# A change to a kernel

A Trainium2 kernel in Tile. Each change is traced through the code before it is run; then its result is given, and at the end why.

## The inputs

From the reference program:

~~~python
kernel_name = 'mk_adj_resnorm_d4_adj_256_c5a1b3'
~~~

The reference program's inputs, by name, type and shape:

~~~text
x: float32 [3327, 256]
adj: float32 [3327, 3327]
L0_gnn_W: float32 [256, 512]
L1_gnn_gcn_w: float32 [256, 256]
L1_gnn_gcn_b: float32 [256]
L1_gnn_ln_g: float32 [256]
L1_gnn_ln_b: float32 [256]
L1_gnn_w_in: float32 [256, 1024]
L1_gnn_conv_w: float32 [512, 4]
L1_gnn_conv_b: float32 [512]
L1_gnn_w_xp: float32 [512, 48]
L1_gnn_w_dt: float32 [16, 512]
L1_gnn_b_dt: float32 [512]
L1_gnn_A_log: float32 [512, 16]
L1_gnn_D_skip: float32 [512]
L1_gnn_w_out: float32 [512, 256]
L2_gnn_W: float32 [256, 256]
L2_gnn_attn_src: float32 [1, 256]
L2_gnn_attn_dst: float32 [1, 256]
L3_gnn_W1: float32 [64, 256]
L3_gnn_W2: float32 [64, 64]
L3_gnn_W3: float32 [64, 256]
L3_gnn_U1: float32 [2, 256, 256]
L3_gnn_U2: float32 [2, 256, 256]
L3_gnn_ln_g: float32 [256]
L3_gnn_ln_b: float32 [256]
~~~

## The kernel

This version passes the check below. Parts that the changes do not touch are left out, as marked.

~~~python
import math
from contextlib import ExitStack, nullcontext
import concourse.bass as bass
import concourse.tile as tile
from concourse import mybir
from concourse.masks import make_identity
from concourse._compat import with_exitstack
F32 = mybir.dt.float32
BF16 = mybir.dt.bfloat16
I32 = mybir.dt.int32
AF = mybir.ActivationFunctionType
ALU = mybir.AluOpType
AX = mybir.AxisListType
PSUM = bass.MemoryType.PSUM
DRAM = bass.MemoryType.DRAM
P = 128
# ... lines 17 to 21 left out
WC = 512
DI = 512
NG = DI // P
DS = 16
# ... lines 26 to 38 left out
def gnn_kernel(ctx: ExitStack, tc: tile.TileContext, n: int, a: dict, out: bass.AP):
# ... lines 40 to 42 left out
    consts = ctx.enter_context(tc.tile_pool(name="consts", bufs=1))
    keep = ctx.enter_context(tc.tile_pool(name="keep", bufs=1))
    small = ctx.enter_context(tc.tile_pool(name="small", bufs=4))
# ... lines 46 to 53 left out
    def load(pool, name):
        t = pool.tile(list(a[name].shape), F32, name=name)
# ... lines 56 to 62 left out
    def rstd_of(dst, var):
        std = small.tile([P, var.shape[1]], F32, name="std")
        nc.scalar.activation(std, var, AF.Sqrt, bias=eps_t)
# ... lines 66 to 70 left out
    def standardize(dst, y, mean, rstd):
        nc.vector.tensor_scalar(dst, y, mean, rstd, op0=ALU.subtract, op1=ALU.mult)
# ... lines 73 to 78 left out
    def transposed(pool, psum, src, name):
        pt = psum.tile([P, D // P, P], F32, name="ps")
# ... lines 81 to 83 left out
        nc.scalar.copy(t, pt)
        return t
    def aggregate(atp, psum, it, rhs, cols, jh=JH, source=None):
# ... lines 87 to 91 left out
            at = atp.tile([P, jh, P], F32, name="at")
# ... lines 93 to 97 left out
    def attend(pool, psum, w, rhs):
        acc = psum.tile([P, D], F32, name="acc")
        for j0 in range(0, nt, 4):
            m = min(4, nt - j0)
            pt = psum.tile([P, 4, P], F32, name="ps")
# ... lines 103 to 105 left out
            nc.scalar.copy(wt[:, :m, :], pt[:, :m, :])
# ... lines 107 to 111 left out
    def projections(wpool, psum):
# ... lines 113 to 116 left out
        for k in range(2):
            pt = psum.tile([DA, P], F32, name="ps")
            nc.tensor.transpose(pt, w1[:, k, :], ident)
            wt = wpool.tile([DA, P], F32, name=f"w1t{k}")
            nc.scalar.copy(wt, pt)
            pw = psum.tile([P, DA], F32, name="ps")
            nc.tensor.matmul(pw, wt, w2, start=True, stop=True)
            for h in range(2):
                nc.scalar.copy(wkq[h][:, k, (1 - h) * DA:(2 - h) * DA], pw)
    with tc.tile_pool(name="l1b", bufs=1) as wpool, tc.tile_pool(name="l1at", bufs=2) as l1at:
        X0 = F[:, :, :D]
        with tc.tile_pool(name="l0", bufs=1) as pool, tc.tile_pool(name="l0w", bufs=2) as work, \
                tc.tile_pool(name="l0at", bufs=4) as atp, \
                tc.tile_pool(name="l0p", bufs=2, space=PSUM) as psum:
            xa = pool.tile([P, nt, D + 1], F32, name="xa")
            nc.vector.memset(xa[:, :, D:], 1.0)
            for it in range(nt):
                if it:
                    acc = aggregate(atp, psum, it, xa, D + 1)
                else:
                    acc = aggregate(atp, psum, it, xa, D + 1, J0, a["x"])
                    w0 = load(pool, "w0")
                xt = work.tile([P, D // P, P], F32, name="xt")
                nc.sync.dma_start(xt, a["xT"][:, :, it * P:(it + 1) * P])
                deg = small.tile([P, 1], F32, name="deg")
                nc.vector.tensor_scalar_add(deg, acc[:, D:D + 1], 1.0)
                nc.vector.reciprocal(rdeg[:, it:it + 1], deg)
                m = work.tile([P, D], F32, name="m")
                nc.vector.tensor_scalar_mul(m, acc[:, :D], rdeg[:, it:it + 1])
                mt = transposed(work, psum, m, "mt")
                po = psum.tile([P, D], F32, name="po")
                for k in range(4):
                    nc.tensor.matmul(po, xt[:, k, :] if k < 2 else mt[:, k - 2, :], w0[:, k, :],
                                     start=(k == 0), stop=(k == 3))
                y = work.tile([P, D], F32, name="y")
                nc.vector.tensor_add(y, po, xa[:, it, :D])
                layernorm(X0[:, it, :], y)
                if it == nt // 2:
                    projections(pool, psum)
# ... lines 156 to 162 stand in the diff
                return tmp.tile([P, NG, 3 + WC], F32, name="t")
            gw = load(wpool, "gcn_w")
            w_dt = wpool.tile([32 * (NG - 1) + DTR, P + D + P], F32, name="w_dt")
            gb, one = w_dt[0:1, P:P + D], w_dt[0:1, P + D:]
            nc.sync.dma_start(gb, bass.AP(tensor=a["gcn_b"].tensor, offset=a["gcn_b"].offset, ap=[[0, 1], [1, D]]))
            nc.vector.memset(one, 1.0)
            def by_channel(name):
                t = wpool.tile([P, D // P], F32, name=name)
                nc.sync.dma_start(t, bass.AP(tensor=a[name].tensor, offset=a[name].offset, ap=[[1, P], [P, D // P]]))
                return t
            g1, b1 = by_channel("ln1_g"), by_channel("ln1_b")
            w_in, conv_w, conv_b, b_dt, d_skip, w_out, A = (
                load(wpool, x) for x in ("w_in", "conv_w", "conv_b", "b_dt", "D_skip", "w_out", "A_log"))
            nc.scalar.activation(A, A, AF.Exp)
            nc.vector.tensor_scalar_mul(A, A, -1.0)
            carry = wpool.tile([P, DS, NG], F32, name="carry")
            nc.vector.memset(carry, 0.0)
            last = wpool.tile([P, NG, 3], F32, name="last")
            nc.vector.memset(last, 0.0)
            w_sp = wpool.tile([P, NG, 32 * (NG - 1) + DTR], F32, name="w_sp")
            nc.vector.memset(w_sp, 0.0)
            for g in range(NG):
                nc.sync.dma_start(w_dt[32 * g:32 * g + DTR, :P], a["w_dt"][:, g * P:(g + 1) * P])
                nc.sync.dma_start(w_sp[:, :, 32 * g:32 * g + DTR], a["w_xp"][:, :, :DTR])
            for k in range(2):
                nc.sync.dma_start(w_sp[:, :, 32 * k + DTR:32 * k + DTR + DS],
                                  a["w_xp"][:, :, DTR + k * DS:DTR + (k + 1) * DS])
            wg = wpool.tile([P, 2, D + 2], F32, name="wg")
            nc.sync.dma_start(wg[:, :, :D], a["gat_w"])
            for k, v in enumerate(("attn_src", "attn_dst")):
                r = scratch()[:, 0, :D]
                nc.sync.dma_start(r, bass.AP(tensor=a[v].tensor, offset=a[v].offset, ap=[[0, P], [1, D]]))
                for i in range(2):
                    scr = scratch()[:, 0, :D]
                    nc.vector.scalar_tensor_tensor(scr, wg[:, i, :D], 1.0, r, op0=ALU.mult, op1=ALU.mult,
                                                   accum_out=wg[:, i, D + k:D + k + 1])
            mhalf = wpool.tile([P, 4], F32, name="mhalf")
            nc.vector.memset(mhalf, -0.5)
            ends = []
            while not ends or ends[-1] < npad:
                prev = ends[-1] if ends else 0
                ends.append(min(npad, prev + min(WC, (len(ends) + 1) * P)))
# ... lines 205 to 210 stand in the diff
            def convolve():
                rest = []
                full = 0
                for it in range(nt):
                    cb = cpsum.tile([P, 2, D], F32, name="cb")
                    acc, tp = cb[:, 0, :], cb[:, 1, :]
                    for j in range(nt):
                        if j % JC == 0:
                            m = min(JC, nt - j)
                            at = l1at.tile([P, JC, P], F32, name="at")
                            nc.sync.dma_start(at[:, :m, :], a["adjT"][it][:, j:j + m, :])
                        nc.tensor.matmul(acc, at[:, j % JC, :], X0[:, j, :], start=(j == 0), stop=(j == nt - 1))
                        if j % JC == JC - 1:
                            if rest:
                                rest.pop(0)()
                            yield full
                    m = cwork.tile([P, D], F32, name="m")
                    nc.scalar.copy(m, acc)
                    if rest:
                        rest.pop(0)()
                    yield full
                    if rest:
                        rest.pop(0)()
                        full += 1
                    for k in range(2):
                        nc.tensor.transpose(tp[:, k * P:(k + 1) * P], m[:, k * P:(k + 1) * P], ident)
                    mt = cwork.tile([P, D], F32, name="m")
                    nc.scalar.copy(mt, tp)
# ... lines 239 to 241 left out
                    h = cwork.tile([P, D], F32, name="hn")
# ... lines 243 to 250 left out
                    def norm(h=h, rs=rs, nb=nb):
                        tc.keep_in_program_order(nc.scalar.activation(h, h, AF.Identity, scale=rs, bias=nb))
                    def turn(it=it, h=h):
                        c = next(x for x in range(nch) if it * P < ends[x])
                        i = it * P - starts[c]
                        if i == 0:
                            hTs[c] = ch.tile([P, D // P, WC], F32, name="hT")
                        pt = psum.tile([P, WC], F32, name="ps")
                        for k in range(2):
                            nc.tensor.transpose(pt[:, k * P:(k + 1) * P], h[:, k * P:(k + 1) * P], ident)
                        for k in range(2):
                            nc.scalar.activation(hTs[c][:, k, i:i + P], pt[:, k * P:(k + 1) * P], AF.Identity,
                                                 scale=g1[:, k:k + 1], bias=b1[:, k:k + 1])
                    rest = [measure, lambda: None, norm, turn]
                    while it == 0 and rest:
                        rest.pop(0)()
# ... lines 267 to 275 left out
            def pump(steps=1, tiles=0):
                nonlocal done
                while steps > 0 or done < min(tiles, nt):
                    t = next(stream, None)
                    if t is None:
                        return values()
                    done, steps = t, steps - 1
            def values():
# ... lines 284 to 288 left out
                pt = psum.tile([P, WC], F32, name="ps")
                for k in range(2):
                    nc.tensor.transpose(pt[:, k * P:(k + 1) * P], X[:, it, k * P:(k + 1) * P], ident)
                xt = cwork.tile([P, D], F32, name="m")
                nc.scalar.copy(xt, pt[:, :D])
                po = psum.tile([P, WC], F32, name="ps")
                for k in range(2):
                    nc.tensor.matmul(po[:, :D + 2], xt[:, k * P:(k + 1) * P], wg[:, k, :], start=(k == 0), stop=(k == 1))
                nc.scalar.copy(col[:, it, :], po[:, D:D + 2])
                g = F[:, it, D:]
                nc.scalar.activation(g, col[:, it, 0:1], AF.Exp, scale=0.2)
                nc.scalar.mul(F[:, it, :D], po[:, :D], g)
            def project(c, g, w):
                ps = psum.tile([P, WC], F32, name="ps")
                for k in range(2):
                    nc.tensor.matmul(ps[:, :w], w_in[:, k, g * P:(g + 1) * P], hTs[c][:, k, :w],
                                     start=(k == 0), stop=(k == 1))
                return ps[:, :w]
            def head(c):
                w = ends[c] - starts[c]
                xc = scratch()
                nc.gpsimd.tensor_copy(xc[:, :, :3], last)
                u = us[c] = ch.tile([P, NG, WC], F32, name="u", bufs=1)[:, :, :w]
                for g in range(NG + 1):
                    if g < NG:
                        nc.scalar.copy(xc[:, g, 3:3 + w], project(c, g, w))
                        nc.scalar.activation(u[:, g, :], xc[:, g, 0:w], AF.Identity, scale=conv_w[:, g, 0:1],
                                             bias=conv_b[:, g:g + 1])
# ... lines 317 to 329 stand in the diff
                                     start=(g == 0), stop=(g == NG - 1))
                left = scratch()[:w_sp.shape[2], 0, :w]
                nc.scalar.copy(left, ps[:w_sp.shape[2], :w])
                bc = rows_of[c] = l1d.tile([2, DS, w], F32, name=f"bc{c}")
                for k in range(2):
                    nc.sync.dma_start(bc[k], left[32 * k + DTR:32 * k + DTR + DS])
                yield None
                v, e = (scratch()[:, :, :w] for _ in range(2))
                for g0 in range(0, NG, 2):
                    pair = [psum.tile([P, WC], F32, name="ps") for _ in range(2)]
                    with tc.high_priority():
                        for g, ps in enumerate(pair, g0):
                            k = slice(32 * g, 32 * g + DTR)
                            nc.tensor.matmul(ps[:, :w], w_dt[k, :P], left[k], start=True, stop=True)
                    for g, ps in enumerate(pair, g0):
# ... lines 345 to 363 stand in the diff
            def gate_input(c, i):
                m = us[c].shape[2] // P
                if i == 0:
                    szs[c] = ch.tile([P, WC // P, DI], F32, name="sz", bufs=1)[:, :m, :]
                ps = psum.tile([P, DI], F32, name="ps")
                for k in range(2):
# ... lines 370 to 410 stand in the diff
                        nc.tensor.matmul(y[:, g * P:(g + 1) * P], h[:, g, i * P:(i + 1) * P], ident, is_transpose=True,
                                         start=(first and g == 0), stop=(last and g == NG - 1))
            def gate(c, ys):
                for i, y in enumerate(ys):
                    nc.vector.tensor_mul(szs[c][:, i, :], y, szs[c][:, i, :])
            def gated(c, i):
                pt = psum.tile([P, NG, P], F32, name="ps")
                for g in range(NG):
                    nc.tensor.transpose(pt[:, g, :], szs[c][:, i, g * P:(g + 1) * P], ident)
                gt = tmp.tile([P, NG, P], F32, name="gt", bufs=1)
                nc.scalar.copy(gt, pt)
                return gt
            def residual(c, i, gt):
                it = starts[c] // P + i
                po = psum.tile([P, WC], F32, name="ps")[:, :D]
                for g in range(NG):
                    nc.tensor.matmul(po, gt[:, g, :], w_out[:, g, :], start=(g == 0), stop=(g == NG - 1))
                nc.vector.tensor_add(X[:, it, :], X0[:, it, :], po)
            def back(c):
                m = szs[c].shape[1]
                mv = small.tile([P, WC // P, 2], F32, name="mvc")
                ahead = gated(c, 0)
                for i in range(m):
                    gt, ahead = ahead, gated(c, i + 1) if i + 1 < m else None
                    residual(c, i, gt)
                    stats(mv[:, i, :], X[:, starts[c] // P + i, :])
                rs = small.tile([P, WC // P], F32, name="rsc")
                power(rs[:, :m], mv[:, :m, 1])
                nb = small.tile([P, WC // P], F32, name="nbc")
                nc.gpsimd.tensor_tensor(nb[:, :m], mv[:, :m, 0], rs[:, :m], op=ALU.mult)
                nc.gpsimd.tensor_scalar(nb[:, :m], nb[:, :m], -1.0, None, op0=ALU.mult)
                yield
                for i in range(m):
                    it = starts[c] // P + i
                    x = nc.scalar.activation(X[:, it, :], X[:, it, :], AF.Identity, scale=rs[:, i:i + 1], bias=nb[:, i:i + 1])
                    if i == 0:
                        tc.keep_in_program_order(x)
                nonlocal ready
# ... lines 449 to 502 stand in the diff
            for i in range(m):
                it = starts[nch - 1] // P + i
                gt, ahead = ahead, gated(nch - 1, i + 1) if i + 1 < m else None
                residual(nch - 1, i, gt)
                mv = small.tile([P, 2], F32, name="mv")
                stats(mv, X[:, it, :])
                rs, nb = (small.tile([P, 1], F32, name=x) for x in ("rs", "nb"))
                power(rs, mv[:, 1:2])
                nc.gpsimd.tensor_scalar(nb, mv[:, 0:1], rs, -1.0, op0=ALU.mult, op1=ALU.mult)
                nc.scalar.activation(X[:, it, :], X[:, it, :], AF.Identity, scale=rs, bias=nb)
                while valued < ready:
                    values()
                ready = it + 1
            while valued < nt:
                values()
    half = nt // 2 * P
    nseg = npad // SEG
    with tc.tile_pool(name="l3", bufs=1) as pool, tc.tile_pool(name="l3d", bufs=1, space=DRAM) as dram:
        kT = [pool.tile([2 * DA, half], F32, name=f"kT{p}") for p in range(2)]
        qd = [dram.tile([nt, 2 * DA, P], F32, name=f"qd{p}") for p in range(2)]
        mhalf = pool.tile([P, 1], F32, name="mhalf")
        nc.vector.memset(mhalf, -0.5)
        def power(rs, mv):
            nc.gpsimd.tensor_scalar(rs, mv[:, 1:2], EPS, None, op0=ALU.add)
            nc.gpsimd.tensor_tensor(rs, rs, mhalf, op=ALU.pow)
        def key_and_query(work, ps, p, it, xt):
            h, j = divmod(it * P, half)
            for k in range(2):
                nc.tensor.matmul(ps, wkq[h][:, k, :], xt[:, k, :], start=(k == 0), stop=(k == 1))
            key, query = (slice(x * DA, (x + 1) * DA) for x in (h, 1 - h))
            nc.scalar.copy(kT[p][key, j:j + P], ps[key, :])
            q = work.tile([2 * DA, P], F32, name="q")
            nc.scalar.copy(q[query, :], ps[query, :])
            for x in (0, DA):
                nc.sync.dma_start(qd[p][it, x:x + DA, :], q[query, :])
        def layer2_any():
            with tc.tile_pool(name="l2", bufs=1) as pool, tc.tile_pool(name="l2w", bufs=2) as work, \
                    tc.tile_pool(name="l2p", bufs=3, space=PSUM) as psum:
# ... lines 541 to 546 left out
                for it in range(nt):
# ... lines 548 to 551 left out
                    nc.scalar.copy(H[:, it, :], po)
                    for k, v in enumerate((asr, ads)):
# ... lines 554 to 556 left out
                for j0 in range(0, nt, 4):
                    m = min(4, nt - j0)
                    pt = psum.tile([P, 4, P], F32, name="ps")
                    for j in range(m):
                        nc.tensor.transpose(pt[:, j, :], col[:, j0 + j, 0:1].to_broadcast([P, P]), ident)
                    nc.scalar.copy(src[:, j0 * P:(j0 + m) * P], pt[:, :m, :].rearrange("p a b -> p (a b)"))
                for it in range(nt):
# ... lines 564 to 569 left out
                    nc.scalar.activation(sn, src[:, :n], AF.Identity, bias=col[:, it, 1:2])
# ... lines 571 to 575 left out
                    nc.scalar.activation(sn, sn, AF.Exp, bias=neg)
# ... lines 577 to 585 left out
                    nc.scalar.activation(ex, ex, AF.Exp)
                    nc.vector.scalar_tensor_tensor(o, o, 0.0, X[:, it, :], op0=ALU.max, op1=ALU.add)
                    nc.vector.scalar_tensor_tensor(X[:, it, :], ex, -1.0, o, op0=ALU.add, op1=ALU.add)
# ... lines 589 to 594 left out
                    key_and_query(work, psum.tile([P, P], F32, name="ps"), 0, it, xt)
        with tc.tile_pool(name="l2c", bufs=1) as cpool:
            fit = cpool.tile([1, 1], I32, name="fit")
            ats = [cpool.tile([P, min(JH, nt - j0), P], F32, name=f"at{j0}") for j0 in range(0, nt, JH)]
            for k, at in enumerate(ats):
                nc.sync.dma_start(at, a["adjT"][0][:, k * JH:k * JH + at.shape[1], :])
            with tc.tile_pool(name="l2a", bufs=1) as wpool, \
                    tc.tile_pool(name="l2p", bufs=3, space=PSUM) as psum:
# ... lines 603 to 606 left out
                pm = psum.tile([2, P], F32, name="ps")
# ... lines 608 to 612 left out
                ps = psum.tile([1, 1], F32, name="ps")
# ... lines 614 to 618 left out
                nc.scalar.activation(q, col[:, :, 0], AF.Exp, scale=0.8)
                eps = cpool.tile([P, nt], F32, name="eps")
                nc.scalar.activation(eps, col[:, :, 1], AF.Exp, scale=-1.0)
                nc.vector.tensor_scalar_mul(eps, eps, 1e-8)
                r = cpool.tile([P, npad], F32, name="r")
                for j0 in range(0, nt, 4):
                    m = min(4, nt - j0)
                    pt = psum.tile([P, 4, P], F32, name="ps")
                    for j in range(m):
                        nc.tensor.transpose(pt[:, j, :], col[:, j0 + j, 1:2].to_broadcast([P, P]), ident)
                    nc.scalar.activation(r[:, j0 * P:(j0 + m) * P], pt[:, :m, :].rearrange("p a b -> p (a b)"),
                                         AF.Exp, scale=-0.8)
            def layer2():
                with tc.tile_pool(name="l2", bufs=1) as pool, tc.tile_pool(name="l2w", bufs=2) as work, \
                        tc.tile_pool(name="l2at", bufs=4) as atp, \
                        tc.tile_pool(name="l2p", bufs=3, space=PSUM) as psum:
                    def project(it):
                        xt = transposed(work, psum, X[:, it, :], "xt")
                        key_and_query(work, psum.tile([P, P], F32, name="ps"), 0, it, xt)
                    for it in range(nt):
                        acc = psum.tile([P, D + 1], F32, name="acc")
                        for j0 in range(0, nt, JH):
                            m = min(JH, nt - j0)
                            if it:
                                at = atp.tile([P, JH, P], F32, name="at")
# ... lines 644 to 647 left out
                            nc.vector.tensor_tensor(
                                w[:, :m, :], r[:, None, it * P:(it + 1) * P].to_broadcast([P, m, P]),
                                q[:, j0:j0 + m, None].to_broadcast([P, m, P]), op=ALU.max)
# ... lines 651 to 662 left out
                        nc.scalar.activation(ex, ex, AF.Exp)
                        o = work.tile([P, D], F32, name="o")
                        nc.scalar.activation(o, acc[:, :D], AF.Relu, scale=den)
                        nc.vector.scalar_tensor_tensor(o, ex, -1.0, o, op0=ALU.add, op1=ALU.add)
# ... lines 667 to 671 left out
                        nc.gpsimd.tensor_scalar(X[:, it, :], o, mv[:, 0:1], rs, op0=ALU.subtract, op1=ALU.mult)
# ... lines 673 to 681 left out
        for k, x in enumerate((-0.5, -1.0, 0.3, 1.5)):
# ... lines 683 to 689 left out
        if npad > n:
            nc.vector.reduce_sum(valid, ident[:, P - (npad - n):], axis=AX.X)
            nc.vector.tensor_scalar(valid, valid, -1.0, 1.0, op0=ALU.mult, op1=ALU.add)
# ... lines 693 to 697 left out
        here = tc.keep_in_program_order
        def in_order(op):
            return lambda *x, **k: tc.keep_in_program_order(op(*x, **k))
        def scores(work, psum, p, q, e):
            copy = in_order(nc.scalar.copy) if p else nc.scalar.copy
# ... lines 703 to 705 left out
            for c0 in range(0, half, KC):
                pl = psum.tile([P, 2, 512], F32, name="sc", bufs=1)
                ws = [min(KC, n - c0 - h * half) for h in range(2)]
                with tc.high_priority() if not p else nullcontext():
                    for h, w in enumerate(ws):
# ... lines 711 to 716 left out
                if ws[0] == ws[1]:
                    copy(halves[:, :, c0:c0 + ws[0]], pl[:, :, :ws[0]])
                else:
                    for h, w in enumerate(ws):
                        copy(halves[:, h, c0:c0 + w], pl[:, h, :w])
                yield
        def aggregated(atp, psum, it, rhs, each=J3):
# ... lines 724 to 726 left out
                at = atp.tile([P, J3, P], F32, name="at")
# ... lines 728 to 734 left out
        def diffused(work, atp, psum, p, it, out, each=J3):
# ... lines 736 to 738 left out
            if p:
                s = work.tile([P, D], F32, name="s")
                nc.sync.dma_start(s, sd[it])
                nc.gpsimd.tensor_tensor(t, t, s, op=ALU.add)
# ... lines 743 to 746 left out
            nc.vector.scalar_tensor_tensor(d, acc, rd, t, op0=ALU.mult, op1=ALU.add)
            out.append(d)
        def attended(work, psum, e, rhs, tp=2, copy=nc.scalar.copy):
            acc = psum.tile([P, D], F32, name="acc")
            for j0 in range(0, nt, 4):
# ... lines 752 to 756 left out
                copy(wt[:, :m, :], pt[:, :m, :])
# ... lines 758 to 762 left out
        def last_of(steps):
            *_, x = steps
# ... lines 765 to 779 left out
        def crossing(work, v, top, base, lim, add=ALU.add, reached=ALU.is_ge):
            k = top.shape[1]
            cs = work.tile([P, k], F32, name="cs", bufs=1)
            nc.vector.tensor_tensor_scan(cs, ones[:, :k], top, initial=base, op0=ALU.mult, op1=add)
# ... lines 784 to 793 left out
        def search_short(work, sm, e, total, v, kept):
# ... lines 795 to 799 left out
            nc.scalar.activation(e, e, AF.Exp, bias=neg, accum_out=total)
            nc.scalar.activation(top, top, AF.Exp, bias=neg)
# ... lines 802 to 806 left out
        def search_long(work, sm, e, total, v, kept, halves=False):
# ... lines 808 to 814 left out
            here(nc.scalar.activation(junk, e, AF.Exp, bias=neg[:, 0:1], scale=0.5, accum_out=root))
            yield
            here(nc.scalar.activation(e, e, AF.Exp, bias=neg[:, 1:2], accum_out=total))
# ... lines 818 to 827 left out
            here(nc.scalar.activation(junk, e, AF.Relu, bias=nc1, accum_out=f1))
            yield
            here(nc.scalar.activation(junk, e, AF.Sign, bias=c1, scale=-1.0, accum_out=sg))
            yield
            nc.vector.tensor_scalar(k1, sg, -0.5, npad / 2, op0=ALU.mult, op1=ALU.add)
            nc.vector.scalar_tensor_tensor(m1, k1, c1, f1, op0=ALU.mult, op1=ALU.add)
            rc, na = t("rc"), t("na")
            nc.vector.reciprocal(rc, c1)
            nc.vector.tensor_scalar(na, m1, lim, rc, op0=ALU.add, op1=ALU.mult)
            den, nu, p, q = t("den"), t("nu"), t("p"), t("q")
            nc.vector.tensor_scalar(den, k1, 0.5, UNDER, op0=ALU.mult, op1=ALU.add)
            nc.vector.reciprocal(den, den)
            nc.vector.tensor_scalar(nu, na, UNDER, den, op0=ALU.add, op1=ALU.mult)
            nc.vector.tensor_scalar(p, nu, 0.0, 1.0, op0=ALU.max, op1=ALU.add)
# ... lines 842 to 848 left out
            nc.gpsimd.tensor_tensor(big, k1, na, op=ALU.subtract)
            nc.gpsimd.tensor_scalar(big, big, 32.0, HUGE, op0=ALU.is_lt, op1=ALU.mult)
            s, dm, ends, same = t("s"), t("dm"), t1(sm, "ends", 2), t("same")
            nc.gpsimd.tensor_tensor(s, c2, c1, op=ALU.subtract)
            nc.gpsimd.tensor_scalar(same, s, 0.0, None, op0=ALU.is_equal)
            nc.gpsimd.tensor_tensor(s, s, same, op=ALU.add)
            nc.gpsimd.tensor_scalar(ends, factors[:, 2:], k1, 1.0, op0=ALU.mult, op1=ALU.max)
            yield
            here(nc.scalar.activation(junk, e, AF.Relu, bias=nc2, accum_out=f2))
            yield
            here(nc.scalar.activation(junk, e, AF.Sign, bias=c2, scale=-1.0, accum_out=sg))
            yield
            nc.vector.tensor_scalar(k2, sg, -0.5, npad / 2, op0=ALU.mult, op1=ALU.add)
            nc.vector.scalar_tensor_tensor(m2, k2, c2, f2, op0=ALU.mult, op1=ALU.add)
# ... lines 863 to 865 left out
            nc.vector.tensor_scalar(s, s, ends[:, 0:1], ends[:, 1:2], op0=ALU.max, op1=ALU.min)
            nc.vector.reciprocal(s, s)
            c3 = t("c3")
            nc.vector.scalar_tensor_tensor(c3, c2, UNDER, m2, op0=ALU.mult, op1=ALU.add)
            nc.vector.tensor_scalar(c3, c3, lim, s, op0=ALU.add, op1=ALU.mult)
            nc.vector.scalar_tensor_tensor(c3, c3, c2, big, op0=ALU.add, op1=ALU.max)
            rest, base = t("rest"), t("base")
            cand = candidates(work)
            for h, r in enumerate((rest, base)):
# ... lines 875 to 882 left out
            nc.gpsimd.tensor_scalar(base, base, rest, total, op0=ALU.add, op1=ALU.subtract)
# ... lines 884 to 886 left out
            cs = crossing(work, v, top, base, lim, ALU.subtract, ALU.is_le)
# ... lines 888 to 893 left out
            nc.vector.tensor_scalar(upper, upper, v, 0.0, op0=ALU.is_equal, op1=ALU.add, accum_out=r[:, :1])
            nc.vector.tensor_sub(r[:, :1], r[:, 1:], r[:, :1])
            drops = sm.tile([P, 2, 8], F32, name="drop")
            nc.vector.tensor_tensor(drops, count[:, None, :].to_broadcast([P, 2, 8]),
                                    r[:, :, None].to_broadcast([P, 2, 8]), op=ALU.is_ge)
            nc.vector.tensor_scalar(drops, drops, -HUGE, v, op0=ALU.mult, op1=ALU.add)
            sums = t1(sm, "sums", 2)
            for i, c in enumerate((0, half)):
                drop = drops[:, i, :]
                part = e[:, c:c + half]
                with tc.issue_after(bound[0].ins):
# ... lines 905 to 919 left out
        def first(work, psum, it, acc, f, xf):
# ... lines 921 to 924 left out
            for i, v in enumerate((xf, xa)):
# ... lines 926 to 932 left out
            for k in range(4):
                mm = nc.tensor.matmul(ps[:, 0, :], xt[:, k, :], (u1 if k < 2 else u2)[:, 0, k % 2, :],
                                      start=(k == 0), stop=(k == 3))
                if k == 0:
                    tc.keep_in_program_order(mm)
# ... lines 938 to 944 left out
            nc.scalar.copy(Y[:, it, :], ps[:, 1, :])
            nc.scalar.copy(G[:, it, :], pg[:, 0, :])
            key_and_query(work, pg[:, 1, :P], 1, it, xt[:, 2:, :])
            yield
        def second(work, psum, it, acc, f, xf):
            h = work.tile([P, D], F32, name="h")
            nc.vector.scalar_tensor_tensor(h, acc, f, xf, op0=ALU.mult, op1=ALU.add)
            xb = work.tile([P, D], F32, name="t")
            nc.gpsimd.tensor_tensor(xb, X[:, it, :], b3, op=ALU.add)
# ... lines 954 to 958 left out
            nc.gpsimd.tensor_scalar(h, h, mv[:, 0:1], rs, op0=ALU.subtract, op1=ALU.mult)
            nc.gpsimd.tensor_tensor(h, h, g3, op=ALU.mult)
            nc.gpsimd.tensor_tensor(h, h, xb, op=ALU.add)
# ... lines 962 to 969 left out
            here(nc.scalar.activation(h, h, AF.Identity, scale=rs, bias=nb))
# ... lines 971 to 973 left out
        def unresolved(sm, psum, p):
# ... lines 975 to 977 left out
            nc.vector.scalar_tensor_tensor(a, tot, -TOP_P, kept, op0=ALU.mult, op1=ALU.add)
            nc.vector.scalar_tensor_tensor(f1, tot, tol, a, op0=ALU.mult, op1=ALU.add)
            nc.vector.tensor_scalar(f1, f1, 0.0, None, op0=ALU.is_ge)
            nc.vector.tensor_sub(a, a, v)
            nc.vector.scalar_tensor_tensor(f2, tot, -tol, a, op0=ALU.mult, op1=ALU.add)
            nc.vector.scalar_tensor_tensor(f1, f2, 0.0, f1, op0=ALU.is_lt, op1=ALU.mult)
            nc.vector.tensor_scalar(f1, f1, -1.0, 1.0, op0=ALU.mult, op1=ALU.add)
# ... lines 985 to 991 left out
        def both(*parts):
            parts = list(parts)
            while parts:
                parts = [x for x in parts if next(x, parts) is not parts]
        with tc.tile_pool(name="l3w", bufs=2) as work, tc.tile_pool(name="l3s", bufs=4) as sm, \
                tc.tile_pool(name="l3at", bufs=3) as atp:
# ... lines 998 to 1004 left out
            with tc.tile_pool(name="l3p", bufs=2, space=PSUM) as psum:
                es, searches, xfs, todo = {}, {}, [], None
                for i in range(-1, nt):
                    parts = []
                    if i + 1 < nt:
                        parts.append(start(0, i + 1, es, searches, search_short))
                    more = range(len(xfs), min(nt, i + DL + 1))
                    for j in more[:1]:
                        parts.append(diffused(work, atp, psum, 0, j, xfs))
                    both(*parts)
                    if todo is not None:
                        next(todo)
                    if i + 1 < nt:
                        next(searches[i + 1])
                    for j in more[1:]:
                        both(diffused(work, atp, psum, 0, j, xfs))
                    if i >= 0:
                        f = normalizer(sm, kepts[0][:, i:i + 1], tots[0][:, i:i + 1])
                        values = attended(work, psum, es[i], X)
                        next(values)
                        if todo is not None:
                            next(todo)
                        todo = first(work, psum, i, last_of(values), f, xfs[i])
                        next(todo)
                both(todo)
                fl0 = unresolved(sm, psum, 0)
            with tc.tile_pool(name="l3q", bufs=3, space=PSUM) as psum:
                es, searches, xfs = {}, {}, []
                result = iter(())
                for i in range(-2, nt + 1):
                    def search(t):
                        if 0 <= t < nt:
                            next(searches[t])
                    values, logits, spread = iter(()), iter(()), iter(())
                    if 0 < i:
                        values = attended(work, psum, es[i - 1], G, 3, in_order(nc.scalar.copy))
# ... lines 1041 to 1044 left out
                    def slot(products, looks, pair=False):
                        if pair:
                            next(logits, None)
                        for _ in range(products * len(more)):
                            next(spread, None)
                        if pair:
                            next(logits, None)
                        next(values, None)
# ... lines 1053 to 1055 left out
                    next(result, None)
# ... lines 1057 to 1059 left out
                    next(logits, None)
                    next(result, None)
                    for _ in range(3 * len(more)):
                        next(spread, None)
                    next(logits, None)
                    search(i + 2)
                    next(values, None)
                    search(i)
                    next(result, None)
                    slot(3, i + 1, True)
                    slot(3, i + 1, True)
                    for _ in result:
# ... lines 1072 to 1081 left out
                    if 0 < i:
                        f = normalizer(sm, kepts[1][:, i - 1:i], tots[1][:, i - 1:i])
                        result = second(work, psum, i - 1, next(values), f, xfs[i - 1])
# ... lines 1085 to 1091 left out
        def top_p(work, sm, pw, e, total):
# ... lines 1093 to 1098 left out
            for step in (8, 4, 2, 1):
# ... lines 1100 to 1102 left out
                nc.vector.scalar_tensor_tensor(c, d, lo, c, op0=ALU.add, op1=ALU.mult)
# ... lines 1104 to 1106 left out
            for k in range(23):
                over()
                nc.vector.tensor_scalar(d, mass, lim, 0.5 if k < 22 else 1.0, op0=ALU.is_ge, op1=ALU.subtract)
                nc.vector.scalar_tensor_tensor(c, d, bits[:, k:k + 1], c, op0=ALU.mult, op1=ALU.add)
# ... lines 1111 to 1114 left out
            nc.vector.tensor_scalar(ties, ties, d, 1.0, op0=ALU.mult, op1=ALU.add)
            nc.vector.tensor_scalar(junk, e, c, None, op0=ALU.is_equal)
            r = work.tile([P, n], F32, name="rank", bufs=1)
            nc.vector.tensor_tensor_scan(r, junk, junk, initial=0.0, op0=ALU.add, op1=ALU.max)
# ... lines 1119 to 1123 left out
        def again(p, it):
            with tc.tile_pool(name="l3w", bufs=2) as work, tc.tile_pool(name="l3s", bufs=1) as sm, \
                    tc.tile_pool(name="l3at", bufs=2) as atp, tc.tile_pool(name="l3p", bufs=2, space=PSUM) as psum:
# ... lines 1127 to 1135 left out
                nc.vector.tensor_scalar(neg, m8[:, 0:1], -1.0, math.log(1.5), op0=ALU.mult, op1=ALU.add)
                nc.scalar.activation(e, e, AF.Exp, bias=neg, accum_out=total)
# ... lines 1138 to 1141 left out
                both((second if p else first)(work, psum, it, acc, f, xfs[0]))
# ... lines 1143 to 1149 left out
def kernel(**inputs):
# ... lines 1151 to 1154 left out
    n = i["x"].shape[0]
    nt = -(-n // P)
    npad = nt * P
    def rows(w):
        return w.reshape(w.shape[0] // P, P, *w.shape[1:]).swapaxes(0, 1)
    x = np.pad(i["x"], ((0, npad - n), (0, 0)))
    adj = np.pad(i["adj"], ((0, npad - n), (0, npad - n)))
    u = {k: np.stack([rows(m.T) for m in i[f"L3_gnn_{k}"]], 1) for k in ("U1", "U2")}
    arrays = {
        "x": rows(x),
        "xT": rows(x.T),
        "adj": adj[:, :n],
        "adjT": adj.reshape(nt, P, nt, P).transpose(0, 3, 2, 1),
        "w0": rows(i["L0_gnn_W"].T),
        "gcn_w": rows(i["L1_gnn_gcn_w"]),
# ... lines 1170 to 1172 left out
        "w_in": rows(i["L1_gnn_w_in"]),
        "conv_w": rows(i["L1_gnn_conv_w"]),
        "conv_b": rows(i["L1_gnn_conv_b"]),
        "w_xp": rows(i["L1_gnn_w_xp"]),
        "w_dt": i["L1_gnn_w_dt"],
        "b_dt": rows(i["L1_gnn_b_dt"]),
        "A_log": rows(i["L1_gnn_A_log"]),
        "D_skip": rows(i["L1_gnn_D_skip"]),
        "w_out": rows(i["L1_gnn_w_out"]),
        "gat_w": rows(i["L2_gnn_W"].T),
        "attn_src": i["L2_gnn_attn_src"],
        "attn_dst": i["L2_gnn_attn_dst"],
        "W1": rows(i["L3_gnn_W1"].T),
        "W2": i["L3_gnn_W2"].T,
        "W3": rows(i["L3_gnn_W3"].T),
# ... lines 1188 to 1194 left out
    aps = {
        k: nc.dram_tensor(f"in_{k}", v.shape, mybir.dt.from_np(v.dtype), kind="ExternalInput").ap()
# ... lines 1197 to 1203 left out
~~~

## The check

Each version is built for the chip and then run in the instruction-level simulator with its race detector on. The run must end, and the outputs must be finite and agree with the reference within bounds. A version can fail by a data race, a semaphore race, a deadlock, NaN or inf, wrong values, a read of memory that it has not written, or a refusal by the build. The simulator fills memory that was never written with NaN and refuses most reads of bytes that still belong to an earlier tile. Tile gives a tile its slot at its first write; tiles of one tag take their slots in the order in which the code first writes them, while other ready work may be reordered; a deadlock over slots is found when the kernel is built. The race detector takes semaphore waits and drains, with what follows from them, as order. Queue order serves between TensorE's matmuls and transposes, except in the row-tile case below; on another engine it does not order a compute instruction's write after an earlier compute instruction's read, whatever the distance. It also counts as data races, when nothing orders them, two engines on one PSUM bank and 32-partition quadrant, reads included; two matmuls from different row tiles of one tiling mode into one bank and quadrant; and two Pool instructions in which different Q7 cores both read or both write the same 16 partitions, the cores being counted from each operand's start partition. A wait on an engine's compute instruction covers its earlier compute instructions. Most reads of SBUF or PSUM bytes last written under another tensor's name are refused, padding included.

## Change 1, to the kernel above

~~~diff
--- before.py
+++ after.py
@@ -156,7 +156,8 @@
         with tc.tile_pool(name="l1aw", bufs=1) as cwork, tc.tile_pool(name="l1c", bufs=2) as ch, \
                 tc.tile_pool(name="l1t", bufs=3) as tmp, tc.tile_pool(name="l1s", bufs=2) as work, \
                 tc.tile_pool(name="l1y", bufs=1, space=PSUM) as ypsum, \
-                tc.tile_pool(name="l1p", bufs=3, space=PSUM) as psum, \
+                tc.tile_pool(name="l1p", bufs=1, space=PSUM) as psum, \
+                tc.tile_pool(name="l1a", bufs=2, space=PSUM) as apsum, \
                 tc.tile_pool(name="l1d", bufs=1, space=DRAM) as l1d, \
                 tc.tile_pool(name="l1q", bufs=1, space=PSUM) as cpsum:
             def scratch():
@@ -205,6 +206,7 @@
             nch = len(ends)
             starts = [0] + ends[:-1]
             hTs, us, szs, rows_of = {}, {}, {}, {}
+            pin = tc.keep_in_program_order
             def power(rs, var):
                 nc.gpsimd.tensor_scalar(rs, var, EPS, None, op0=ALU.add)
                 nc.gpsimd.tensor_tensor(rs, rs, mhalf[:, :var.shape[1]], op=ALU.pow)
@@ -317,13 +319,14 @@
                     if g:
                         ug = u[:, g - 1, :]
                         for k in range(1, 4):
-                            nc.vector.scalar_tensor_tensor(ug, xc[:, g - 1, k:k + w], conv_w[:, g - 1, k:k + 1], ug,
-                                                           op0=ALU.mult, op1=ALU.add)
+                            pin(nc.vector.scalar_tensor_tensor(ug, xc[:, g - 1, k:k + w], conv_w[:, g - 1, k:k + 1],
+                                                               ug, op0=ALU.mult, op1=ALU.add))
                     if g < NG:
                         yield None
                 nc.gpsimd.tensor_copy(last, xc[:, :, w:w + 3])
                 yield None
-                nc.scalar.activation(u, u, AF.Silu)
+                for g in range(NG):
+                    nc.scalar.activation(u[:, g, :], u[:, g, :], AF.Silu)
                 ps = psum.tile([P, WC], F32, name="ps")
                 for g in range(NG):
                     nc.tensor.matmul(ps[:w_sp.shape[2], :w], w_sp[:, g, :], u[:, g, :],
@@ -345,19 +348,21 @@
                         nc.scalar.activation(v[:, g, :], ps[:, :w], AF.Identity, bias=b_dt[:, g:g + 1])
                         nc.scalar.activation(e[:, g, :], ps[:, :w], AF.Abs, bias=b_dt[:, g:g + 1])
                     yield None
-                nc.scalar.activation(e, e, AF.Exp, scale=-1.0)
                 e1 = scratch()[:, :, :w]
-                nc.scalar.activation(e1, e, AF.Identity, bias=1.0)
+                for g in range(NG):
+                    nc.scalar.activation(e[:, g, :], e[:, g, :], AF.Exp, scale=-1.0)
+                    nc.scalar.activation(e1[:, g, :], e[:, g, :], AF.Identity, bias=1.0)
                 yield None
-                nc.vector.scalar_tensor_tensor(e, e1, 1.0, e, op0=ALU.subtract, op1=ALU.subtract)
+                pin(nc.vector.scalar_tensor_tensor(e, e1, 1.0, e, op0=ALU.subtract, op1=ALU.subtract))
                 yield None
-                nc.scalar.activation(e1, e1, AF.Ln)
+                for g in range(NG):
+                    nc.scalar.activation(e1[:, g, :], e1[:, g, :], AF.Ln)
                 yield None
-                nc.vector.tensor_sub(e1, e1, e)
-                dt = ch.tile([P, NG, WC], F32, name="dt", bufs=1)[:, :, :w]
-                nc.vector.scalar_tensor_tensor(dt, v, 0.0, e1, op0=ALU.max, op1=ALU.add)
-                du = by_group(ch.tile([P, NG * (1 + WC)], F32, name="du", bufs=1), w)
-                nc.vector.tensor_mul(du[:, :, 1:], dt, u)
+                pin(nc.vector.tensor_sub(e1, e1, e))
+                dt = ch.tile([P, NG, WC], F32, name="dt", bufs=2)[:, :, :w]
+                pin(nc.vector.scalar_tensor_tensor(dt, v, 0.0, e1, op0=ALU.max, op1=ALU.add))
+                du = ch.tile([P, NG, WC], F32, name="du", bufs=1)[:, :, :w]
+                pin(nc.vector.tensor_mul(du, dt, u))
                 for g in range(NG):
                     nc.scalar.mul(u[:, g, :], u[:, g, :], d_skip[:, g:g + 1])
                 yield c, dt, du
@@ -370,41 +375,37 @@
                     nc.tensor.matmul(ps, hTs[c][:, k, i * P:(i + 1) * P], w_in[:, k, DI:],
                                      start=(k == 0), stop=(k == 1))
                 nc.scalar.copy(szs[c][:, i, :], ps)
-            dAs, dbs = ([cwork.tile([P, NG * (1 + WC)], F32, name=f"{x}{i}") for i in range(m)]
-                        for x, m in (("dA", 2), ("db", 3)))
-            def by_group(t, w):
-                return t[:, :NG * (1 + w)].rearrange("p (g w) -> p g w", g=NG)
-            lines = [cwork.tile([P, 2, 1 + WC], F32, name=f"row{i}") for i in range(3)]
-            for r in lines:
-                nc.vector.memset(r[:, 0, 0:1], 1.0)
-            def row(c, s):
+            hs, prods = ([cwork.tile([P, NG, WC], F32, name=f"{x}{i}") for i in range(2)] for x in ("h", "hc"))
+            lines = [cwork.tile([P, 2, WC], F32, name=f"row{i}") for i in range(3)]
+            def row(k):
+                c, s = states[k]
                 w = us[c].shape[2]
-                r = lines[(c * DS + s) % 3][:, :, :1 + w]
-                nc.sync.dma_start(r[:, :, 1:], rows_of[c][None, :, s, :].to_broadcast([P, 2, w]))
+                r = lines[k % 3][:, :, :w]
+                nc.sync.dma_start(r, rows_of[c][None, :, s, :].to_broadcast([P, 2, w]))
                 return r
-            def decay(x, s):
-                c, dt, du = x
+            def decay(k, g):
+                c, dt, _ = xs[states[k][0]]
                 w = dt.shape[2]
-                dA = by_group(dAs[s % 2], w)
-                if s < 2 and (c == 0 or w != ends[c - 1] - starts[c - 1]):
-                    nc.gpsimd.memset(dA[:, :, 0:1], 0.0)
-                for g in range(NG):
-                    nc.scalar.activation(dA[:, g, 1:], dt[:, g, :], AF.Exp, scale=A[:, g, s:s + 1])
-                nc.scalar.copy(du[:, :, 0], carry[:, s, :])
-            def feed(x, s, B):
-                du = x[2]
-                w = du.shape[2] - 1
-                tc.keep_in_program_order(nc.vector.tensor_mul(
-                    by_group(dbs[(x[0] * DS + s) % 3], w), du, B[:, 0:1, :].to_broadcast([P, NG, 1 + w])))
-            def scan(x, s):
-                w = x[1].shape[2]
-                h = dbs[(x[0] * DS + s) % 3]
-                m = NG * (1 + w)
-                nc.vector.tensor_tensor_scan(h[:, :m], dAs[s % 2][:, :m], h[:, :m],
-                                             initial=0.0, op0=ALU.mult, op1=ALU.add)
-                h = by_group(h, w)
-                nc.scalar.copy(carry[:, s, :], h[:, :, w])
-                return h[:, :, 1:]
+                dA = apsum.tile([P, WC], F32, name="dA")[:, :w]
+                with tc.issue_after(decays[-1].ins) if decays else nullcontext():
+                    decays.append(nc.scalar.activation(dA, dt[:, g, :], AF.Exp,
+                                                       scale=A[:, g, states[k][1]:states[k][1] + 1]))
+                return dA
+            def feed(k):
+                du = xs[states[k][0]][2]
+                w = du.shape[2]
+                nc.gpsimd.tensor_tensor(hs[k % 2][:, :, :w], du, rows[k][:, 0:1, :].to_broadcast([P, NG, w]), op=ALU.mult)
+            def scan(k, g, dA):
+                c, s = states[k]
+                h = hs[k % 2][:, g, :dA.shape[1]]
+                pin(nc.vector.tensor_tensor_scan(h, dA, h, initial=carry[:, s, g:g + 1] if c else 0.0,
+                                                 op0=ALU.mult, op1=ALU.add))
+            def product(k):
+                h, r = hs[k % 2], rows.pop(k)
+                w = r.shape[2]
+                g = prods[k % 2][:, :, :w]
+                pin(nc.vector.tensor_mul(g, h[:, :, :w], r[:, 1:2, :].to_broadcast([P, NG, w])))
+                return g
             def add_up(ys, h, first=False, last=False):
                 for i, y in enumerate(ys):
                     for g in range(NG):
@@ -449,54 +450,54 @@
                 ready = ends[c] // P
                 yield
             pump(tiles=ends[0] // P)
-            x = None
+            xs, decays = {}, []
             for i, x in enumerate(head(0)):
                 if i % 2:
                     pump()
+            xs[0] = x
             states = [(c, s) for c in range(nch) for s in range(DS)]
-            rows = [row(*states[0]), row(*states[1])]
-            decay(x, 0)
-            feed(x, 0, rows[0])
+            rows = {k: row(k) for k in range(2)}
+            for k in range(2):
+                feed(k)
+            dAs = [decay(0, g) for g in range(2)]
             ys = ahead = None
-            for c in range(nch):
+            for k, (c, s) in enumerate(states):
                 w = us[c].shape[2]
-                for s in range(DS):
-                    if s + 1 < DS:
-                        nxt = (x, s + 1)
-                    else:
-                        nxt = (y, 0) if c + 1 < nch else None
-                    k = c * DS + s + 2
-                    if k < len(states):
-                        rows.append(row(*states[k]))
-                    if nxt:
-                        decay(*nxt)
-                    h = scan(x, s)
-                    if s == 0 and c:
+                if k + 2 < len(states):
+                    rows[k + 2] = row(k + 2)
+                for g in range(NG):
+                    scan(k, g, dAs.pop(0))
+                    if g < 2:
+                        dAs.append(decay(k, g + 2))
+                    elif k + 1 < len(states):
+                        dAs.append(decay(k + 1, g - 2))
+                with tc.high_priority():
+                    nc.scalar.copy(carry[:, s, :], hs[k % 2][:, :, w - 1])
+                if DS - 13 <= s < DS - 1 and c + 1 < nch:
+                    if s == DS - 13:
+                        pump(steps=0, tiles=ends[c + 1] // P)
+                        ahead = head(c + 1)
+                    xs[c + 1] = next(ahead)
+                h = product(k)
+                if k + 2 < len(states):
+                    feed(k + 2)
+                if s == 0:
+                    if c:
                         gate(c - 1, ys)
-                    if nxt:
-                        feed(*nxt, rows[1])
-                    nc.vector.tensor_mul(h, h, rows.pop(0)[:, 1:2, 1:].to_broadcast([P, NG, w]))
-                    if s == 0:
-                        ys = [ypsum.tile([P, DI], F32, name=f"y{i}") for i in range(w // P)]
-                        add_up(ys, us[c], first=True)
-                    add_up(ys, h, last=(s == DS - 1))
-                    if s == 0 and c:
-                        tail = back(c - 1)
-                    if s in (0, 4) and c:
-                        next(tail)
-                    if 2 <= s < 2 + w // P:
-                        gate_input(c, s - 2)
-                    if s == 8:
-                        nc.scalar.activation(szs[c], szs[c], AF.Silu)
-                    if c or s % 4 < 3:
-                        pump()
-                    if DS - 13 <= s < DS - 1 and c + 1 < nch:
-                        if s == DS - 13:
-                            pump(steps=0, tiles=ends[c + 1] // P)
-                            ahead = head(c + 1)
-                        y = next(ahead)
-                if c + 1 < nch:
-                    x = y
+                    ys = [ypsum.tile([P, DI], F32, name=f"y{i}") for i in range(w // P)]
+                    add_up(ys, us[c], first=True)
+                add_up(ys, h, last=(s == DS - 1))
+                if s == 0 and c:
+                    tail = back(c - 1)
+                if s in (0, 4) and c:
+                    next(tail)
+                if 2 <= s < 2 + w // P:
+                    gate_input(c, s - 2)
+                if s == 8:
+                    for i in range(w // P):
+                        nc.scalar.activation(szs[c][:, i, :], szs[c][:, i, :], AF.Silu)
+                if c or s % 4 < 3:
+                    pump()
             gate(nch - 1, ys)
             m = us[nch - 1].shape[2] // P
             ahead = gated(nch - 1, 0)
~~~

### Trace

1. The diff, hunk by hunk.
 - Pools: "l1p" goes from 3 to 1 buffers; a new PSUM pool "l1a" has 2.
 - `pin` becomes a name for `tc.keep_in_program_order`.
 - `head`, first part: convolution ops are pinned; Silu on `u` is split by group.
 - `head`, second part: Exp, Identity and Ln are split by group; Vector ops are pinned; `dt` goes to 2 buffers; `du` becomes [P, NG, WC] without a carry column.
 - State helpers: `dAs`, `dbs` and `by_group` go. `hs` and `prods` (two each) arrive, rows shrink to WC, `dA` moves to PSUM per group, `feed` moves to Pool, and the scan runs per group with `initial=carry`.
 - Main loop: one loop over `states`, with `rows` a dict and `xs` and `decays` added; the final Silu is split by tile.

2. PSUM banks. `y0..y3` are [128, 512] fp32, 2 KiB each: 4 banks. `cb` is [128, 2, 256]: 1 bank. "ps" was 3, so 8 in all. Now "ps" is 1 and "dA" 2: 4 + 1 + 1 + 2 = 8, the eight banks the Trainium skill's PSUM page gives. It fits.

3. SBUF. Out go five tiles of NG·(1+WC) = 2052 fp32, 8208 bytes each: 41040. In come four of 8192 (`hs`, `prods`) and one more `dt` of 8192: 40960. `du` and the three lines shrink a little too. No growth.

4. Legality of the new operands. `nc.scalar.activation(dA, ...)` writes fp32 to PSUM, and the PSUM page permits 4-byte ScalarE writes. The scan reads `dA` from PSUM and `h` from SBUF: one PSUM tensor input, within the VectorE limit of one. `initial=carry[:, s, g:g + 1]` is a [P, 1] operand. Pool's `feed` touches `hs`, `du` and `rows`, all SBUF, so GpSimd's exclusion from PSUM is kept.

5. Does `head` yield its tuple in time? Its yields: four for g = 0..3, one after `last`, one after the `bc` DMAs, two in the `g0` loop, one after Exp, one after the subtraction, one after Ln, then `c, dt, du`: 12. `DS - 13 <= s < DS - 1` is s = 3..14, also 12 calls. At s = 14 `xs[c + 1]` holds the tuple, then `feed(k + 2)` for (c+1, 0) uses it, and `decay(k + 1, 0)` at s = 15 follows. `row(k + 2)` at s = 14 needs `rows_of[c + 1]`, set on the sixth call, s = 8. In time.

6. State buffers. At k = 0, `dAs` holds groups 0 and 1; after scans 0 and 1 it receives 2 and 3, after scans 2 and 3 it receives state 1's groups 0 and 1. The third `dA` waits for scan(0, 0), already emitted. `hs[k % 2]` is rewritten by `feed(k + 2)` after `product(k)` and the carry copy. Line (k+2)%3 was last used by state k-1, whose feed and product precede it. Last trip: both `k + 2 < len(states)` and `k + 1 < len(states)` fail, so nothing extra is queued. For c = 0 the initial is 0.0; for later chunks `carry[:, s, :]` was written by chunk c-1. Every new tile is written before it is read: `prods` by `product`, `lines` over `:w` by the DMA, `hs` by `feed`.

7. `du` has one buffer. `feed` for (c, 15) is issued at s = 13, before the new `du` is written at s = 14. `dt` is still read by decays at s = 15, but now has two buffers. No cycle here.

8. "ps" now has one slot. Does `pair = [psum.tile([P, WC], F32, name="ps") for _ in range(2)]` still run? The second matmul must wait for the first tile's release, which needs only `nc.scalar.activation(v[:, g, :], ps[:, :w], ...)` and its Abs twin. Those depend on the first matmul and on `v` and `e`, not on the second tile. They stand later in the code, but are ready work on another engine. `v` and `e` take "t" slots three and one; `xc` in slot one is released by the convolution and the `last` copy, already emitted. The pair serializes and does not lock.

9. Other users of "ps": `project`, `turn`, `gate_input` and the `w_sp` product in `head` each fill one tile and empty it by ScalarE. `values` copies `pt` into `xt` before `po` is first written. None needs two live tiles.

10. `gated` and `back` are unchanged, but take from the same pool. `back` runs
 `gt, ahead = ahead, gated(c, i + 1) if i + 1 < m else None`
 `residual(c, i, gt)`.
 `gated` writes `pt = psum.tile([P, NG, P], F32, name="ps")` by four transposes, then `nc.scalar.copy(gt, pt)` into `gt = tmp.tile([P, NG, P], F32, name="gt", bufs=1)`. Can `gated(c, 1)` finish before `residual(c, 0)`?

11. By hand with m = 2. `gated(c, 0)` fills ps, copies to gt#0 and releases ps. For i = 0, `gated(c, 1)` comes first: its transposes take the only "ps" slot for pt#1. Its copy is the first write of gt#1, and the single "gt" slot still belongs to gt#0. gt#0 is released after the matmuls of `residual(c, 0)`, `nc.tensor.matmul(po, gt[:, g, :], ...)`. Their `po` is a "ps" tile first written after pt#1 in code order, so it waits for pt#1's slot. pt#1 is released only by the copy into gt#1. Cycle: copy(gt#1) → residual(0) matmuls → release of pt#1 → copy(gt#1).

12. Can reordering escape? Tiles of one tag are first written in code order, so `po` cannot go before pt#1, and neither slot has a second buffer. With three "ps" buffers, `po` had its own slot, the matmuls ran, gt#0 was freed and the copy went on. The shrink to `bufs=1` is exactly what closes the ring.

13. Is m ever 2? `ends` grows by `min(WC, (len(ends) + 1) * P)`: 128, then 256, then 384, then 512. With npad of at least 384, chunk 1 has m = 2 or more; for 640 or more, chunk 2 does too. Only npad of 256 or less would give m = 1 throughout. The node count is 3327 by the printed input `x: float32 [3327, 256]`, so npad is 3328 and chunk 1 has m = 2. The last chunk's loop carries the same `gated(nch - 1, i + 1)` before `residual(nch - 1, i, gt)`, so it locks too wherever m > 1.

14. Weighing: the new scan, feed and decay path traces clean, banks and SBUF fit, and the pair merely serializes. The one fault is the slot cycle between the single "ps" and the single "gt", certain on every schedule once a chunk has two tiles. Slots are resolved at build, so the forecast is a deadlock reported when the kernel is built, before any value or race is examined.

Verdict before the run: it deadlocks (chance of passing: 5 in 100).

### Result

The version deadlocked.

~~~text
DeadlockException: Deadlock detected!
Tile dA_3505 (needed by I-3506, InstActivation from kernel.py::391) is waiting for a slot of tag 'dA' (without tag= or offset=, a tile's tag is its name) of pool 'l1a' (bufs=2); all of that tag's slots are held by dA_3416, dA_3419.
Tile ps_3468 (needed by I-3469, InstMatmult from kernel.py::428) is waiting for a slot of tag 'ps' (without tag= or offset=, a tile's tag is its name) of pool 'l1p' (bufs=1); all of that tag's slots are held by ps_3461.
Tile gt_3466 (needed by I-3467, InstTensorCopy from kernel.py::422) is waiting for a slot of tag 'gt' (without tag= or offset=, a tile's tag is its name) of pool 'l1t' (bufs=1); all of that tag's slots are held by gt_3459.
Tile cb_3633 (needed by I-3636, InstMatmult from kernel.py::224) is waiting for a slot of tag 'cb' (without tag= or offset=, a tile's tag is its name) of pool 'l1q' (bufs=1); all of that tag's slots are held by cb_3389.
Tile at_3741 (needed by I-3742, InstDMACopy from kernel.py::223) is waiting for a slot of tag 'at' (without tag= or offset=, a tile's tag is its name) of pool 'l1at' (bufs=2); all of that tag's slots are held by at_3634, at_3694.
Tile hn_3589 (needed by I-3590, InstActivation from kernel.py::245) is waiting for a slot of tag 'hn' (without tag= or offset=, a tile's tag is its name) of pool 'l1aw' (bufs=1); all of that tag's slots are held by hn_3361.
If the tiles on a line above must be live at the same time, raise bufs= for their tag or give some of them another tag.
  line 1201, in kernel: with tile.TileContext(nc) as tc:
~~~

## Trying a fix

Step 11 found it: ps_3461 is pt#1, ps_3468 is po, gt_3459 and gt_3466 are gt#0 and gt#1. Running `residual` before the next `gated`, here and in the last chunk's loop that step 13 names, breaks the ring without more PSUM or SBUF.

~~~diff
--- before.py
+++ after.py
@@ -433,6 +433,7 @@
                 ahead = gated(c, 0)
                 for i in range(m):
-                    gt, ahead = ahead, gated(c, i + 1) if i + 1 < m else None
-                    residual(c, i, gt)
+                    residual(c, i, ahead)
+                    if i + 1 < m:
+                        ahead = gated(c, i + 1)
                     stats(mv[:, i, :], X[:, starts[c] // P + i, :])
                 rs = small.tile([P, WC // P], F32, name="rsc")
@@ -504,6 +505,7 @@
             for i in range(m):
                 it = starts[nch - 1] // P + i
-                gt, ahead = ahead, gated(nch - 1, i + 1) if i + 1 < m else None
-                residual(nch - 1, i, gt)
+                residual(nch - 1, i, ahead)
+                if i + 1 < m:
+                    ahead = gated(nch - 1, i + 1)
                 mv = small.tile([P, 2], F32, name="mv")
                 stats(mv, X[:, it, :])
~~~

Each `po` now follows the copy that frees "ps", and each next `gt` follows the matmuls that free the single "gt". No slot count or space changes, and the products are the same. The waits on dA, cb, at and hn are likely downstream. A second lock in a later chunk, or a race that the build failure hid, remains possible; the traced buffer order makes both less likely. Chance of passing: 82 in 100.

The patched version passed the check.

The run confirms that breaking the ring cures the deadlock for the check; the patched version was not run on a chip. With the ring gone, the waits that the forecast called likely downstream no longer stop the build. The patch adds no slot; it puts the next `gated` behind the current `residual`, so the next `pt` waits for the `tensor_add` that frees `po`. The two loops were patched together, so neither edit is proven alone.

## Why change 1 failed

The rule comes from the check's text: a slot is given at first write, and tiles of one tag are first written in code order. A lookahead is therefore unsafe if it waits for a slot that can be freed only by an instruction that waits behind it for a slot that it holds until then. The same lookahead passed before because "l1p" had `bufs=3`, so `po` had a slot of its own.

On a chip. The build stops while the instructions are being ordered, so no program exists and nothing reaches a chip.

The trace in hindsight. The forecast of a deadlock was right. Steps 10 to 12 decided it, and they hold: the message prints both halves of the ring that step 11 traced by hand.

Step 13 argued for a chunk of two tiles from the node count; the message confirms that one exists. Step 6 traced slots without weighing the program-order pins. The patched version passes with every pin in place, so the 'dA' wait in the message was no separate lock.

To carry over. When a change cuts the buffers of a shared tag, look for a lookahead that fills the next tile before the current one is consumed, and check whether the consumer needs the same tag while the lookahead's copy waits for a slot that only the consumer can free.
